# Reordering of the expert-weight staging, the expert padding writes and the residual reload in a decoder layer with mixture-of-experts

A Trainium2 kernel in raw Bass, reviewed for correctness before it was run.

## The reference

~~~python
import numpy as np
import jax
import jax.numpy as jnp
def _softmax(x, axis=-1):
    return jax.nn.softmax(x, axis=axis)
def _gelu(x):
    return jax.nn.gelu(x, approximate=True)
def _silu(x):
    return jax.nn.silu(x)
def _sigmoid(x):
    return jax.nn.sigmoid(x)
def _layernorm(x, axis=-1, eps=1e-05):
    m = jnp.mean(x, axis=axis, keepdims=True)
    v = jnp.var(x, axis=axis, keepdims=True)
    return (x - m) / jnp.sqrt(v + eps)
def _scatter_add(tgt, idx, src, axis=0):
    return tgt.at[idx].add(src)
def _segment_sum(src, seg, n):
    return jax.ops.segment_sum(src, seg, n)
kernel_name = 'mk_decoder_postln_d1_seqx_r4_56aba6'
def setup_inputs(seed: int=0):
    np.random.seed(seed)
    _w = jnp.asarray
    def _rec_inputs():
        import jax
        import jax.numpy as jnp
        _rk = jax.random.key(seed)
        x = 7.22e-05 + 1 * jax.random.normal(jax.random.fold_in(_rk, 1), (16, 256, 256), jnp.float32)
        _lenS = 256 - jax.random.randint(jax.random.fold_in(_rk, 7), (16,), 0, max(1, 256 // 4) + 1, jnp.int32)
        _lenS2 = 120 - jax.random.randint(jax.random.fold_in(_rk, 8), (16,), 0, max(1, 120 // 4) + 1, jnp.int32)
        _ctx_1024P = jax.random.normal(jax.random.fold_in(_rk, 11), (16, 16, 256), jnp.float32)
        _ctx_1024c = jax.random.dirichlet(jax.random.fold_in(_rk, 511), 0.3 * jnp.ones((16,), jnp.float32), (16, 120))
        _ctx_1024t = jnp.einsum('bsk,bkd->bsd', _ctx_1024c, _ctx_1024P)
        _ctx_1024t = _ctx_1024t * jax.lax.rsqrt(jnp.mean(jnp.square(_ctx_1024t)) + 1e-12) * 0.953939
        ctx_1024 = -4.77421e-07 + 0.031248 * (_ctx_1024t + 0.3 * jax.random.normal(jax.random.fold_in(_rk, 611), (16, 120, 256), jnp.float32))
        return (x, ctx_1024)
    x, ctx_1024 = _rec_inputs()
    def _L0_attn_setup():
        import jax, jax.numpy as jnp
        import numpy as np
        EMBED = 256
        HEADS = 16
        HEAD_DIM = EMBED // HEADS
        RANK = 8
        ALPHA = 16
        SCALE_LORA = ALPHA / RANK
        def _lora_linear(x, W, b, A, B):
            return x @ W.T + b + SCALE_LORA * (x @ A.T @ B.T)
        key = jax.random.key(seed)
        ks = jax.random.split(key, 17)
        d = {'x': jax.random.normal(ks[0], (2, 512, EMBED), dtype=jnp.float32)}
        names = ['q', 'k', 'v', 'o']
        i = 1
        for n in names:
            d[f'W{n}'] = jax.random.normal(ks[i], (EMBED, EMBED), dtype=jnp.float32) * 0.02
            i += 1
            d[f'b{n}'] = jnp.zeros((EMBED,), dtype=jnp.float32)
            d[f'A{n}'] = jax.random.normal(ks[i], (RANK, EMBED), dtype=jnp.float32) * 0.02
            i += 1
            d[f'B{n}'] = jax.random.normal(ks[i], (EMBED, RANK), dtype=jnp.float32) * 0.02
            i += 1
        return d
    _L0_attn_all = _L0_attn_setup()
    _L0_attn_in = {k: v for k, v in _L0_attn_all.items() if k in ('Wq', 'bq', 'Aq', 'Bq', 'Wk', 'bk', 'Ak', 'Bk', 'Wv', 'bv', 'Av', 'Bv', 'Wo', 'bo', 'Ao', 'Bo')}
    del _L0_attn_all
    def _L0_xattn_setup():
        import jax, jax.numpy as jnp
        import numpy as np
        E, T, H, F = (8, 256, 256, 1024)
        key = jax.random.key(seed)
        k1, k2, k3 = jax.random.split(key, 3)
        x = jax.random.normal(k1, (E, T, H), dtype=jnp.float32)
        w1 = jax.random.normal(k2, (E, F, H), dtype=jnp.float32) * (1.0 / np.sqrt(H))
        w2 = jax.random.normal(k3, (E, F, H), dtype=jnp.float32) * (1.0 / np.sqrt(F))
        return {'x': x, 'w1': w1, 'w2': w2}
    _L0_xattn_all = _L0_xattn_setup()
    _L0_xattn_in = {k: v for k, v in _L0_xattn_all.items() if k in ()}
    del _L0_xattn_all
    def _L0_ffn_setup():
        import jax, jax.numpy as jnp
        import numpy as np
        TOP_K = 2
        key = jax.random.key(seed)
        k1, k2, k3, k4 = jax.random.split(key, 4)
        B, T, C, E = (4, 512, 256, 8)
        x = jax.random.normal(k1, (B, T, C), dtype=jnp.float32)
        Wg = jax.random.normal(k2, (C, E), dtype=jnp.float32) * 0.02
        W1 = jax.random.normal(k3, (E, C, 4 * C), dtype=jnp.float32) * 0.02
        W2 = jax.random.normal(k4, (E, 4 * C, C), dtype=jnp.float32) * 0.02
        return {'x': x, 'Wg': Wg, 'W1': W1, 'W2': W2}
    _L0_ffn_all = _L0_ffn_setup()
    _L0_ffn_in = {k: v for k, v in _L0_ffn_all.items() if k in ('Wg', 'W1', 'W2')}
    del _L0_ffn_all
    return {'x': x, 'ctx_1024': ctx_1024, 'L0_attn_Wq': _L0_attn_in['Wq'], 'L0_attn_bq': _L0_attn_in['bq'], 'L0_attn_Aq': _L0_attn_in['Aq'], 'L0_attn_Bq': _L0_attn_in['Bq'], 'L0_attn_Wk': _L0_attn_in['Wk'], 'L0_attn_bk': _L0_attn_in['bk'], 'L0_attn_Ak': _L0_attn_in['Ak'], 'L0_attn_Bk': _L0_attn_in['Bk'], 'L0_attn_Wv': _L0_attn_in['Wv'], 'L0_attn_bv': _L0_attn_in['bv'], 'L0_attn_Av': _L0_attn_in['Av'], 'L0_attn_Bv': _L0_attn_in['Bv'], 'L0_attn_Wo': _L0_attn_in['Wo'], 'L0_attn_bo': _L0_attn_in['bo'], 'L0_attn_Ao': _L0_attn_in['Ao'], 'L0_attn_Bo': _L0_attn_in['Bo'], 'L0_ffn_Wg': _L0_ffn_in['Wg'], 'L0_ffn_W1': _L0_ffn_in['W1'], 'L0_ffn_W2': _L0_ffn_in['W2']}
def reference(x, ctx_1024, L0_attn_Wq, L0_attn_bq, L0_attn_Aq, L0_attn_Bq, L0_attn_Wk, L0_attn_bk, L0_attn_Ak, L0_attn_Bk, L0_attn_Wv, L0_attn_bv, L0_attn_Av, L0_attn_Bv, L0_attn_Wo, L0_attn_bo, L0_attn_Ao, L0_attn_Bo, L0_ffn_Wg, L0_ffn_W1, L0_ffn_W2):
    import jax
    import jax.numpy as jnp
    def _L0_attn_ref(x, Wq, bq, Aq, Bq, Wk, bk, Ak, Bk, Wv, bv, Av, Bv, Wo, bo, Ao, Bo):
        import jax, jax.numpy as jnp
        import numpy as np
        EMBED = 256
        HEADS = 16
        HEAD_DIM = EMBED // HEADS
        RANK = 8
        ALPHA = 16
        SCALE_LORA = ALPHA / RANK
        def _lora_linear(x, W, b, A, B):
            return x @ W.T + b + SCALE_LORA * (x @ A.T @ B.T)
        N, S, _ = x.shape
        Q = _lora_linear(x, Wq, bq, Aq, Bq).reshape(N, S, HEADS, HEAD_DIM)
        K = _lora_linear(x, Wk, bk, Ak, Bk).reshape(N, S, HEADS, HEAD_DIM)
        V = _lora_linear(x, Wv, bv, Av, Bv).reshape(N, S, HEADS, HEAD_DIM)
        energy = jnp.einsum('nqhd,nkhd->nhqk', Q, K) / jnp.sqrt(jnp.float32(HEAD_DIM))
        attn = jax.nn.softmax(energy, axis=-1)
        out = jnp.einsum('nhqk,nkhd->nqhd', attn, V).reshape(N, S, EMBED)
        return _lora_linear(out, Wo, bo, Ao, Bo)
    def _L0_xattn_ref(x, w1, w2):
        import jax, jax.numpy as jnp
        import numpy as np
        E, T, H, F = (8, 256, 256, 1024)
        h = jnp.einsum('eth,efh->etf', x, w1)
        g = jax.nn.gelu(h, approximate=True)
        out = jnp.einsum('etf,efh->eth', g, w2)
        return out
    def _L0_ffn_ref(x, Wg, W1, W2):
        import jax, jax.numpy as jnp
        import numpy as np
        TOP_K = 2
        B, T, C = x.shape
        E = W1.shape[0]
        xf = x.reshape(-1, C)
        N = xf.shape[0]
        gate = jax.nn.softmax(xf @ Wg, axis=-1)
        top_w, top_i = jax.lax.top_k(gate, TOP_K)
        top_w = top_w / (top_w.sum(axis=-1, keepdims=True) + 1e-09)
        h = jnp.maximum(jnp.einsum('nc,ecf->nef', xf, W1), 0.0)
        y = jnp.einsum('nef,efc->nec', h, W2)
        comb = jnp.zeros((N, E), dtype=xf.dtype).at[jnp.arange(N)[:, None], top_i].add(top_w)
        out = jnp.einsum('nec,ne->nc', y, comb)
        return out.reshape(B, T, C)
    x = _layernorm(x + _L0_attn_ref(x, L0_attn_Wq, L0_attn_bq, L0_attn_Aq, L0_attn_Bq, L0_attn_Wk, L0_attn_bk, L0_attn_Ak, L0_attn_Bk, L0_attn_Wv, L0_attn_bv, L0_attn_Av, L0_attn_Bv, L0_attn_Wo, L0_attn_bo, L0_attn_Ao, L0_attn_Bo), axis=-1)
    x = _layernorm(x + _L0_xattn_ref(x, ctx_1024, ctx_1024), axis=-1)
    x = _layernorm(x + _L0_ffn_ref(x, L0_ffn_Wg, L0_ffn_W1, L0_ffn_W2), axis=-1)
    return x
_drawn_inputs = setup_inputs
def setup_inputs(seed=0):
    import zlib
    import numpy as np
    out = dict(_drawn_inputs(seed))
    spreads = {'L0_attn_bq': (0.0, 0.8),
     'L0_attn_bk': (0.0, 2.0),
     'L0_attn_bv': (0.0, 0.1),
     'L0_attn_bo': (0.0, 0.365)}
    factors = {'L0_attn_Wq': 8.0,
     'L0_attn_Aq': 8.0,
     'L0_attn_Bq': 8.0,
     'L0_attn_Wk': 8.0,
     'L0_attn_Ak': 8.0,
     'L0_attn_Bk': 8.0,
     'L0_attn_Wv': 6.314,
     'L0_attn_Av': 8.0,
     'L0_attn_Bv': 8.0,
     'L0_attn_Ao': 8.0,
     'L0_attn_Bo': 8.0}
    for name, (base, spread) in spreads.items():
        noise = np.random.default_rng([zlib.crc32(name.encode()), seed]).standard_normal(out[name].shape)
        drawn = base * np.exp(spread * noise) if base else spread * noise
        out[name] = jnp.asarray(drawn.astype(out[name].dtype))
    for name, factor in factors.items():
        out[name] = (out[name] * factor).astype(out[name].dtype)
    return out
~~~

## The kernel before

This version passed the check below.

Parts that the change does not touch are left out, as marked.

~~~python
import concourse.bass as bass
from concourse import mybir
from contextlib import ExitStack
class Chain:
    def __init__(self, eng, sem, piece, steps):
        self.eng, self.sem, self.base, self.steps, self.n = eng, sem, piece * steps, steps, 0
    def __call__(self, ins, wait=None):
        self.n += 1
        assert self.n <= self.steps
        ins.then_inc(self.sem, 1)
        if wait:
            wait(self.eng, (self.sem, self.base + self.n))
        else:
            self.eng.wait_ge(self.sem, self.base + self.n)
    def end(self):
        assert self.n == self.steps, (self.n, self.steps)
class Stages:
    def __init__(self, i, batches):
        self.next = 0 <= i + 1 < batches
        self.cur = 0 <= i < batches
        self.post = 0 <= i - 1 < batches
        self.cross = 0 <= i - 2 < batches
        self.send = 0 <= i - 3 < batches
def decoder_layer(nc, x, xT, ctx, ctxT, WqT, WkT, WvT, WoT, Aq, Ak, Av, Ao, BqT, BkT, BvT, BoT,
# ... lines 25 to 27 left out
    ALU, ACT, AX = mybir.AluOpType, mybir.ActivationFunctionType, mybir.AxisListType
    ds = bass.ds
    P = 128
    NB, T, C = x.shape
    S2 = ctx.shape[1]
    R = Aq.shape[0]
    LORA = 2.0
    D = 16
    H = C // D
    KC, TC = C // P, T // P
    HG = 4
    G = H // HG
    HR = P // HG
    MROW = 4 * D
    KROWS = MROW + 2
    E, F = W1.shape[0], W1.shape[2]
    FC = F // P
    N = NB * T
    NT = N // P
    ET = 256
    ETC = ET // P
    CAP = N + ET
    TILES = (2 * N + E * (ET - 1)) // ET
    ROW = C + 2
    DROP = 2 * N
    EPS = 1e-5
    XS, WS = 4.0, 16.0
    EXP_MASK, EXP_ONE = 0x7F800000, 1 << 23
    CUM = 288
    GELU_LEAST = -50.0
    GELU_A, GELU_C = 0.044715, 0.7978845608028654
# ... lines 59 to 63 left out
    q_parts = nc.dram_tensor("q_parts", [H, 3, D, T], F32, kind="Internal").ap()
    k_parts = nc.dram_tensor("k_parts", [H, 2, D, T], F32, kind="Internal").ap()
    x2_rows = nc.dram_tensor("x2_rows", [N, C], F32, kind="Internal").ap()
    sent = nc.dram_tensor("sent", [E * CAP, ROW], F32, kind="Internal").ap()
    mixed = nc.dram_tensor("mixed", [2 * N, C], F32, kind="Internal").ap()
# ... lines 69 to 71 left out
    with es:
        def sem(name):
            return es.enter_context(nc.semaphore(name))
        def pb(name):
            return es.enter_context(nc.psum_tensor(name, [P, 512], F32))
# ... lines 77 to 100 left out
        STAGES = 3
# ... lines 102 to 188 left out
        S = [pb(f"S{i}") for i in range(2)]
        ST = [pb(f"ST{i}") for i in range(2)]
        PV = [pb(f"PV{i}") for i in range(2)]
        M = [pb(f"M{i}") for i in range(2)]
        HB = [S[0], S[1], ST[0], ST[1]]
        YB, XB = PV, M[0]
# ... lines 195 to 255 left out
        x2T_copied = sem("x2T_copied")
        x2_stored = sem("x2_stored")
        lg_done = sem("lg_done")
        lg_copied = sem("lg_copied")
        choice = sem("choice")
        cum_copied = sem("cum_copied")
        seat_chain = sem("seat_chain")
        rows_sent = sem("rows_sent")
        post_const = sem("post_const")
        table = sem("table")
        pad_sent = sem("pad_sent")
        gating = sem("gating")
        gate_exp = sem("gate_exp")
        tile_loaded = sem("tile_loaded")
        turned = sem("turned")
        xs_high_done = sem("xs_high_done")
        xs_low_done = sem("xs_low_done")
        up_done = sem("up_done")
        hid_high = sem("hid_high")
        hid_low = sem("hid_low")
        down_done = sem("down_done")
        meta_chain = sem("meta_chain")
        dest_ready = sem("dest_ready")
        y_copied = sem("y_copied")
        y_sent = sem("y_sent")
        fin_loaded = [sem(f"fin_loaded{i}") for i in range(2)]
        fx_loaded = sem("fx_loaded")
        fin_chain = sem("fin_chain")
        fin_scale = sem("fin_scale")
        fin_ready = sem("fin_ready")
        fin_stored = [sem(f"fin_stored{i}") for i in range(2)]
        AHEAD = 2
        FOLDS = 4
        CHOICE_STEPS, SEAT_STEPS, TABLE_STEPS = 6, 5, 14
        GELU_STEPS, SIGMOID_STEPS, STAT_STEPS, SCALE_STEPS = 3, 3, 2, 3
        FIN_STEPS = 2 + STAT_STEPS
# ... lines 292 to 295 left out
        def pipeline(eng, body):
            for i in range(-1, 4):
                body(i, Stages(i, NB))
            with eng.Fori(0, NB - 5, 1) as n:
                body(n + 4, Stages(4, NB))
            for i in range(NB - 1, NB + 3):
                body(i, Stages(i, NB))
        def wait_apart(eng, *waits):
            values = [(s, v if isinstance(v, int) else eng.to_reg(v)) for s, v in waits]
            eng.wait_ge(const_ready, 1)
            for s, value in values:
                wait(eng, s, value)
        def at(v, n):
            return v[n] if isinstance(n, int) else v[ds(n, 1)][0]
        def row_of(t, n):
            return t[:, n, :] if isinstance(n, int) else t[:, ds(n, 1), :].rearrange("p a n -> p (a n)")
        def min_of(n):
            return min(n, NB) if isinstance(n, int) else n
        def scored(i, g, st):
            return (i, g + AHEAD, st.cur) if g < G - AHEAD else (i + 1, g + AHEAD - G, st.next)
        @block.sync
        def _(sp):
            for w_sb, w in ((wq, WqT), (wk, WkT), (wv, WvT)):
                sp.dma_start(w_sb[:, :, :], w.rearrange("(k p) n -> p k n", p=P)).then_inc(lora_loaded, 16)
            sp.dma_start(bqk[:, 0, :], bq).then_inc(lora_loaded, 16)
            sp.dma_start(bqk[:, 1, :], bk).then_inc(lora_loaded, 16)
            sp.dma_start(bv_all[:, :], bv.rearrange("(a n) -> a n", a=1).to_broadcast([P, C])).then_inc(lora_loaded, 16)
            sp.dma_start(wg[:, :, :], Wg.rearrange("(k p) e -> p k e", p=P)).then_inc(lora_loaded, 16)
            for n, a in enumerate((Aq, Ak, Av)):
                sp.dma_start(lora_a[:, n, :], a).then_inc(lora_loaded, 16)
            for n, b in enumerate((BqT, BkT, BvT, BoT)):
                sp.dma_start(lora_b[:, n, :], b).then_inc(lora_loaded, 16)
            sp.wait_ge(const_ready, 1)
            wo_v = WoT.rearrange("(g j d) n -> j d g n", g=G, j=HG)
            for j in range(HG):
                sp.dma_start(wo[j * HR:j * HR + D, :, :], wo_v[j]).then_inc(wo_loaded, 16)
            sp.dma_start(wo[D:D + 1, 0, :], bo.rearrange("(a n) -> a n", a=1)).then_inc(wo_loaded, 16)
            sp.dma_start(lora_ao[:, :, :].rearrange("r g (j z) -> r (g j) z", z=HR)[:, :, 0:D],
                         Ao.rearrange("r (h d) -> r h d", d=D)).then_inc(wo_loaded, 16)
            for e in range(E):
                if e >= STAGES:
                    sp.wait_ge(low_done, 2 * (e - STAGES + 1))
                sp.dma_start(stage[e % STAGES][:, 0, :].rearrange("p (k f) -> p k f", k=KC), w1_e[e]).then_inc(stage_loaded[e % STAGES], 16)
                sp.dma_start(stage[e % STAGES][:, 1, :].rearrange("p (k f) -> p k f", k=FC), w2_e[e]).then_inc(stage_loaded[e % STAGES], 16)
            sp.wait_ge(low_done, 2 * E)
            sp.wait_ge(scale_done, E + 1)
            sp.wait_ge(fold_done, FOLDS)
            def body(i, st):
                b = i + 1
                if st.next:
                    wait(sp, v_proj, b)
                    sp.dma_start(xT_sb[:, :, :], at(x_ch, b)).then_inc(xT_loaded, 16)
                if st.post:
                    wait(sp, x1_ready, i - 1)
                    sp.dma_start(x_sb[:, :, :], at(x_tok, i - 1)).then_inc(x_loaded, 16)
                    wait(sp, h_done, i - 1)
                    sp.dma_start(cT[:, :, :], at(ctx_ch, i - 1)).then_inc(cT_loaded, 16)
                if st.cross:
                    wait(sp, xo_done, i - 2)
                    sp.dma_start(cr[:, :], at(ctx, i - 2)).then_inc(cr_loaded, 16)
                for g in range(G):
                    if st.next and g < KC:
# ... lines 358 to 362 left out
                    if g == 2 and st.cross:
                        sp.wait_ge(x2_ready, i - 1)
                        x2_v = x2_rows.rearrange("(b c p) n -> b p c n", p=P, c=TC)
                        sp.dma_start(at(x2_v, i - 2), x2[:, :, 0:C]).then_inc(x2_stored, 16)
                    if st.next:
                        wait_apart(sp, (part_sent[g // 2], 80 * (b + 1)), (st_done, H * i + HG * (g + 1)))
                        hd = slice(g * HG, (g + 1) * HG)
                        for dst, row, src in ((qs, 0, q_rows[0:2 * D, hd]), (qs, 2 * D, q_rows[D:3 * D, hd]),
                                              (ks, 0, k_rows[:, hd]), (ks, 2 * D, k_rows[:, hd])):
                            sp.dma_start(dst[row:row + 2 * D, g, :, :].bitcast(F32), src).then_inc(slot_loaded[g], 16)
            pipeline(sp, body)
            def load_tile(t):
                row = sp.value_load(tab[0:1, 1, t:t + 1] if isinstance(t, int) else tab[0:1, 1, ds(t, 1)],
                                    min_val=0, max_val=E * CAP - ET)
                sp.dma_start(xt[:, :, :], sent[ds(row, ET), :].rearrange("(c p) n -> p c n", p=P)).then_inc(tile_loaded, 16)
            sp.wait_ge(x2_stored, 16 * NB)
            sp.wait_ge(rows_sent, 64 * NB)
            sp.dma_start(fx[:, :, :], x2_rows.rearrange("(c p) n -> p c n", p=P)).then_inc(fx_loaded, 16)
            sp.wait_ge(table, TABLE_STEPS)
            sp.wait_ge(pad_sent, 16 * E)
            load_tile(0)
            with sp.Fori(0, TILES - 1, 1) as t:
                sp.wait_ge(turned, t + 1)
                sp.wait_ge(meta_chain, 2 * t + 1)
                load_tile(t + 1)
            sp.wait_ge(y_sent, 16 * ETC * TILES)
            fin_y = [mixed[k * N:(k + 1) * N, :].rearrange("(b c p) n -> b p c n", p=P, c=TC) for k in range(2)]
            def load_fin(n, q):
                b = n * 2 + q
                for k in range(2):
                    sp.dma_start(fy[q][:, k, :, :], at(fin_y[k], b)).then_inc(fin_loaded[q], 16)
            load_fin(0, 0)
            load_fin(0, 1)
            with sp.Fori(0, NB // 2 - 1, 1) as n:
                for q in range(2):
                    sp.wait_ge(fin_chain, FIN_STEPS * (n * 2 + q) + 2)
                    load_fin(n + 1, q)
            for q in range(2):
                sp.wait_ge(fin_stored[q], 16 * NB // 2)
        @block.gpsimd
        def _(pool):
# ... lines 404 to 408 left out
            g.memset(one_col[:, :], 1.0)
            g.iota(iota_e[:, :], pattern=[[1, E]], base=0, channel_multiplier=0, allow_small_or_imprecise_dtypes=True)
            g.iota(count[:, :], pattern=[[CAP, E]], base=0, channel_multiplier=0, allow_small_or_imprecise_dtypes=True)
            g.iota(token[:, :], pattern=[[P, TC]], base=0, channel_multiplier=1, allow_small_or_imprecise_dtypes=True)
            g.memset(wo[:, :, :], 0.0).then_inc(pool_consts, 1)
            pool.wait_ge(pool_consts, 1)
            g.memset(ones_2[:, :], 1.0).then_inc(pool_consts, 1)
            pool.wait_ge(pool_consts, 2)
            g.memset(lora_ao[:, :, :], 0.0).then_inc(const_ready, 1)
            pool.wait_ge(const_ready, 1)
            g.affine_select(out=ident[:, :], in_=ident[:, :], compare_op=ALU.not_equal, fill=1.0,
                            base=0, pattern=[[-1, P]], channel_multiplier=1)
            g.affine_select(out=before[:, :], in_=before[:, :], compare_op=ALU.is_gt, fill=0.0,
                            base=0, pattern=[[1, P]], channel_multiplier=-1).then_inc(const_ready, 1)
            pool.wait_ge(low_done, 2 * E)
            pool.wait_ge(scale_done, E + 1)
            pool.wait_ge(fold_done, FOLDS)
            g.memset(ks[MROW:KROWS, :, :, :].bitcast(F32), 1.0).then_inc(rows_const, 1)
            pool.wait_ge(rows_const, 1)
            g.memset(va[:, :, :, D:HR], 1.0).then_inc(rows_const, 1)
            pool.wait_ge(rows_const, 2)
            def body(i, st):
                if st.cross:
                    wait_apart(pool, (h_copied, i - 1), (mrow_zero, G * min_of(i + 1)))
                    link = Chain(pool, gelu_in, i - 2, GELU_STEPS)
                    link(g.tensor_scalar(hu, hu, 1.0, None, ALU.add), wait_apart)
                    link(g.tensor_tensor(hu, hu, hv, ALU.mult), wait_apart)
                    link(g.tensor_scalar(hu, hu, GELU_LEAST, None, ALU.max), wait_apart)
                    wait_apart(pool, (sigmoid, SIGMOID_STEPS * (i - 1)))
                    g.tensor_tensor(hv, hu, hv, ALU.mult).then_inc(gelu_out, 1)
                    wait_apart(pool, (gelu_out, i - 1))
                for gr in range(G):
                    if st.next:
                        wait_apart(pool, (st_done, H * i + HG * (gr + 1)))
                        g.memset(qs[MROW:KROWS, gr, :, :].bitcast(F32), 0.0).then_inc(mrow_zero, 1)
                    if gr == 0 and st.send:
                        wait_apart(pool, (seat_chain, SEAT_STEPS * (i - 2)))
                        for k in range(2):
                            for c in range(TC):
                                g.indirect_dma_start(
                                    out=sent, out_offset=bass.IndirectOffsetOnAxis(seat_i[:, k, c:c + 1], 0),
                                    in_=x2[:, c, :], in_offset=None).then_inc(rows_sent, 16)
            pipeline(pool, body)
            pool.wait_ge(rows_sent, 64 * NB)
            g.memset(pad[:, :, :], 0.0).then_inc(post_const, 1)
            pool.wait_ge(post_const, 1)
            g.memset(pad[:, :, C:C + 1], float(DROP))
            g.memset(ones_e[:, :], 1.0)
            g.iota(fulls[:, :], pattern=[[ET, N // ET]], base=0, channel_multiplier=0, allow_small_or_imprecise_dtypes=True)
            g.iota(tau[:, :], pattern=[[1, TILES]], base=0, channel_multiplier=0,
                   allow_small_or_imprecise_dtypes=True).then_inc(post_const, 1)
            pool.wait_ge(table, TABLE_STEPS)
            pool.wait_ge(post_const, 2)
            for e in range(E):
                row = pool.value_load(cnt_i[0:1, e:e + 1], min_val=0, max_val=E * CAP - ET)
                pool.dma_start(sent[ds(row, ET), :].rearrange("(c p) n -> p c n", p=P), pad[:, :, :]).then_inc(pad_sent, 16)
            with pool.Fori(0, TILES, 1) as t:
                wait_apart(pool, (y_copied, t + 1), (dest_ready, t + 1))
                for c in range(ETC):
                    g.indirect_dma_start(
                        out=mixed, out_offset=bass.IndirectOffsetOnAxis(dest[:, c:c + 1], 0),
                        in_=ys[:, c, :], in_offset=None, bounds_check=2 * N - 1, oob_is_err=False).then_inc(y_sent, 16)
        @block.scalar
        def _(act):
            a = nc.scalar
            a.preload_act_table_set("natural_log_exp_and_others")
            for e in range(E):
                act.wait_ge(scale_done, e + 1)
                for w in range(2):
                    a.activation(w_high[w][:, e, :], stage[e % STAGES][:, w, :], ACT.Identity,
                                 scale=winv[:, 2 * e + w:2 * e + w + 1]).then_inc(high_done, 1)
            def norm_scale(link, stats, log_var, minus, to):
                a.activation(minus, stats[:, :, 0:1], ACT.Copy, scale=-1.0)
# ... lines 482 to 493 left out
            def body(i, st):
                b = i + 1
                for g in range(G):
# ... lines 497 to 529 left out
                    if g == 1 and st.cross:
                        act.wait_ge(ln2_stats, STAT_STEPS * (i - 1))
                        norm_scale(Chain(act, ln2_scale, i - 2, SCALE_STEPS), mv[:, 1], lnv[:, 1], neg[:, 1], rstd[:, 1])
                        wait(act, x2_stored, 16 * (i - 2))
                        wait(act, rows_sent, 64 * (i - 2))
                        for c in range(TC):
# ... lines 536 to 562 left out
            def turn(t):
                act.wait_ge(turned, t + 1)
                a.activation(xs[0][:, :, :].rearrange("p k t -> p (k t)"), XB[:, :], ACT.Copy, scale=XS).then_inc(xs_high_done, 1)
            def tile(t, more):
                for q in range(FC // 2):
                    act.wait_ge(up_done, FC // 2 * t + q + 1)
                    a.activation(hs[0][:, 2 * q:2 * q + 2, :].rearrange("p f t -> p (f t)"), HB[q][:, :], ACT.Relu).then_inc(hid_high, 1)
                if more:
# ... lines 571 to 576 left out
            turn(0)
            tile(0, True)
            with act.Fori(0, TILES - 2, 1) as t:
                tile(t + 1, True)
            tile(TILES - 1, False)
            out_v = out.rearrange("b (c p) n -> b p c n", p=P)
            def fin(n, q):
# ... lines 584 to 586 left out
                for c in range(TC):
                    a.activation(fo[q][:, c, :], row_of(fx, 2 * (2 * n + q) + c), ACT.Identity, bias=frs[:, q, c, 1:2],
                                 scale=frs[:, q, c, 0:1]).then_inc(fin_ready, 1)
                act.wait_ge(fin_ready, TC * (2 * n + q + 1))
                act.dma_start(at(out_v, 2 * n + q), fo[q][:, :, :]).then_inc(fin_stored[q], 16)
            for q in range(2):
                fin(0, q)
            with act.Fori(0, NB // 2 - 1, 1) as n:
                for q in range(2):
                    fin(n + 1, q)
        @block.vector
        def _(dve):
            v = nc.vector
            dve.wait_ge(lora_loaded, 16 * 14)
            dve.wait_ge(wo_loaded, 16 * 6)
            for n, w_sb in enumerate((wq, wk, wv)):
                dve.wait_ge(lora_done, n + 1)
                flat = w_sb[:, :, :].rearrange("p k n -> p (k n)")
                last = v.scalar_tensor_tensor(flat, (S[0], S[1], ST[0])[n][:, :], LORA, flat, ALU.mult, ALU.add)
                if n:
                    last.then_inc(fold_done, 1)
                else:
                    link = Chain(dve, fold_chain, 0, 1)
                    link(last)
                    v.tensor_scalar(flat, flat, float(D) ** -0.5, None, ALU.mult)
                    v.tensor_scalar(bqk[:, 0, :], bqk[:, 0, :], float(D) ** -0.5, None, ALU.mult).then_inc(fold_done, 1)
            dve.wait_ge(lora_done, 4)
            for n, bank in enumerate((ST[1], PV[0])):
                flat = wo[:, 2 * n:2 * n + 2, :].rearrange("p k n -> p (k n)")
                last = v.scalar_tensor_tensor(flat, bank[:, :], LORA, flat, ALU.mult, ALU.add)
            last.then_inc(fold_done, 1)
            def greatest(e):
                dve.wait_ge(stage_loaded[e % STAGES], 32 * (e // STAGES + 1))
                v.tensor_reduce(absmax[:, :], stage[e % STAGES][:, :, :], AX.X, ALU.max, apply_absolute_value=True).then_inc(absmax_done, 1)
            def low_parts(e):
                for w in range(2):
                    dve.wait_ge(high_done, 2 * e + w + 1)
                    v.scalar_tensor_tensor(w_low[w][:, e, :], stage[e % STAGES][:, w, :], winv[:, 2 * e + w:2 * e + w + 1],
                                           w_high[w][:, e, :], ALU.mult, ALU.subtract).then_inc(low_done, 1)
            greatest(0)
            for e in range(E):
                link = Chain(dve, diag_chain, e, 1)
                dve.wait_ge(absmax_turned, e + 1)
                link(v.tensor_reduce(peak[:, :], M[0][0:2, 0:P], AX.X, ALU.max))
                v.tensor_scalar(diag[:, :], ident[0:2, 0:2], peak[:, 0:1], None, ALU.mult).then_inc(diag_done, 1)
                if e + 1 < E:
                    greatest(e + 1)
                dve.wait_ge(peak_spread, e + 1)
                link = Chain(dve, scale_chain, e, 2)
                pw = wpow[:, 2 * e:2 * e + 2]
                link(v.tensor_scalar(pw, M[1][:, 0:2], 2.0 ** -60, None, ALU.max))
                link(v.tensor_scalar(pw.bitcast(I32), pw.bitcast(I32), EXP_MASK, None, ALU.bitwise_and))
                v.tensor_scalar(winv[:, 2 * e:2 * e + 2].bitcast(I32), pw.bitcast(I32), -1.0, float((254 + 4) * EXP_ONE),
                                ALU.mult, ALU.add).then_inc(scale_done, 1)
                if e:
                    low_parts(e - 1)
            low_parts(E - 1)
            pw_v = wpow[:, :].rearrange("p (e w) -> p e w", w=2)
            v.scalar_tensor_tensor(yscale[:, :], pw_v[:, :, 0], 1.0 / (XS * WS * WS), pw_v[:, :, 1],
                                   ALU.mult, ALU.mult).then_inc(scale_done, 1)
            def norm_stats(eng_sem, piece, z, which, z_done, z_count, part):
                if part == 0:
                    wait_apart(dve, (z_done, z_count))
                    for c in range(TC):
                        last = v.bn_stats(bn[:, which, c, :], z[:, c, :])
                else:
# ... lines 653 to 664 left out
            def divide(piece, pair):
                dve.wait_ge(den_inverse, piece + 1)
                flat = on[:, pair:pair + 2, :].rearrange("p g t -> p (g t)")
                v.tensor_tensor(flat, PV[pair // 2][:, :], flat, ALU.mult).then_inc(norm_done, 1)
            def choose(i):
                dve.wait_ge(lg_copied, i - 1)
                c0 = ds((i - 2) * TC, TC) if not isinstance(i, int) else slice((i - 2) * TC, (i - 1) * TC)
                wait(dve, rows_sent, 64 * (i - 2))
                link = Chain(dve, choice, i - 2, CHOICE_STEPS)
# ... lines 674 to 719 left out
            def body(i, st):
                b = i + 1
                for g in range(G):
                    sb_, sg, s_on = scored(i, g, st)
                    for j in range(HG):
# ... lines 725 to 732 left out
                        if s_on:
                            dve.wait_ge(s_done, H * sb_ + HG * sg + j + 1)
                            v.tensor_reduce(mx[:, :, j], S[j % 2][:, :].rearrange("p (c t) -> p c t", c=TC), AX.X,
                                            ALU.max, negate=True).then_inc(max_done, 1)
                    if s_on:
                        dve.wait_ge(max_done, H * sb_ + HG * (sg + 1))
                        wait(dve, mT_done, G * sb_ + sg)
                        link = Chain(dve, msplit, G * sb_ + sg, 2)
                        link(v.tensor_copy(mm[:, :, 0:HG], mx[:, :, :]))
                        v.tensor_tensor(mm[:, :, HG:2 * HG], mx[:, :, :], mm[:, :, 0:HG].bitcast(F32), ALU.subtract).then_inc(msplit, 1)
                    if g == 3 and st.cross:
                        choose(i)
# ... lines 745 to 748 left out
                    if g < KC and st.next:
                        dve.wait_ge(qk_high, KC * b + g + 1)
                        for n in range(2):
                            last = v.scalar_tensor_tensor(part[:, 2 * n + 1, :], M[0][:, n * T:(n + 1) * T], bqk[:, n, g:g + 1],
                                                          part[:, 2 * n, :].bitcast(F32), ALU.add, ALU.subtract)
                        last.then_inc(qk_low, 1)
                    if g == 3 and st.next:
                        dve.wait_ge(v_proj, b + 1)
                        wait(dve, pv_done, G * b)
                        for c in range(TC):
                            last = v.tensor_tensor(va[:, c, :, 0:D], M[0][:, c * C:(c + 1) * C].rearrange("p (h d) -> p h d", d=D),
                                                   bv_all[:, :].rearrange("p (h d) -> p h d", d=D), ALU.add)
                        last.then_inc(v_ready, 1)
            pipeline(dve, body)
            dve.wait_ge(post_const, 2)
            link = Chain(dve, table, 0, TABLE_STEPS)
            link(v.scalar_tensor_tensor(num[:, :], iota_e[:, :], -float(CAP), count[:, :], ALU.mult, ALU.add))
            link(v.tensor_tensor(over[:, :, :], num[:, :].unsqueeze(2).to_broadcast([P, E, N // ET]),
                                 fulls[:, :].unsqueeze(1).to_broadcast([P, E, N // ET]), ALU.is_gt))
            link(v.tensor_reduce(tiles_of[:, :], over[:, :, :], AX.X, ALU.add))
            link(v.tensor_tensor_scan(last_of[:, :], ones_e[:, :], tiles_of[:, :], 0.0, ALU.mult, ALU.add))
            link(v.tensor_tensor(base_of[:, :], tiles_of[:, :], last_of[:, :], ALU.subtract))
            link(v.tensor_scalar(base_of[:, :], base_of[:, :], float(ET), None, ALU.mult))
            link(v.scalar_tensor_tensor(base_of[:, :], iota_e[:, :], float(CAP), base_of[:, :], ALU.mult, ALU.add))
            link(v.tensor_scalar(num[:, 0:1], last_of[:, E - 1:E], -1.0, None, ALU.add))
            link(v.tensor_scalar(tau[:, :], tau[:, :], num[:, 0:1], None, ALU.min))
            link(v.tensor_tensor(by_e[:, :, :], last_of[:, :].unsqueeze(1).to_broadcast([P, TILES, E]),
                                 tau[:, :].unsqueeze(2).to_broadcast([P, TILES, E]), ALU.is_le))
            link(v.tensor_reduce(tile_e[:, :], by_e[:, :, :], AX.X, ALU.add))
            v.tensor_copy(tab[:, 0, :], tile_e[:, :])
            link(v.tensor_tensor(by_e[:, :, :], iota_e[:, :].unsqueeze(1).to_broadcast([P, TILES, E]),
                                 tile_e[:, :].unsqueeze(2).to_broadcast([P, TILES, E]), ALU.is_equal))
            v.tensor_copy(cnt_i[:, :], count[:, :])
            v.tensor_tensor(by_e[:, :, :], by_e[:, :, :], base_of[:, :].unsqueeze(1).to_broadcast([P, TILES, E]),
                            ALU.mult).then_inc(gating, 1)
            dve.wait_ge(gating, 1)
            link(v.tensor_reduce(tile_row[:, :], by_e[:, :, :], AX.X, ALU.add))
            link(v.scalar_tensor_tensor(tab[:, 1, :], tau[:, :], float(ET), tile_row[:, :], ALU.mult, ALU.add))
            link.end()
            def spread(t):
                return t.unsqueeze(2).to_broadcast([P, NT, E])
            def gating_weights():
# ... lines 791 to 795 left out
                for k in range(2):
                    v.tensor_tensor(chosen[:, k], iota_e[:, :].unsqueeze(1).to_broadcast([P, NT, E]), spread(picked[:, k, :]), ALU.is_equal)
                link(v.tensor_reduce(gmax[:, :], logits[:, :, :], AX.X, ALU.max))
                link(v.tensor_tensor(gate[:, :, :], logits[:, :, :], spread(gmax[:, :]), ALU.subtract))
                dve.wait_ge(gate_exp, 1)
                link(v.tensor_reduce(gsum[:, :], gate[:, :, :], AX.X, ALU.add))
                link(v.reciprocal(gsum[:, :], gsum[:, :]))
                link(v.tensor_tensor(gate[:, :, :], gate[:, :, :], spread(gsum[:, :]), ALU.mult))
                for k in range(2):
                    last = v.tensor_tensor(gprod[:, k, :, :], chosen[:, k, :, :], gate[:, :, :], ALU.mult)
                link(last)
                link(v.tensor_reduce(weight[:, :, :], gprod[:, :, :, :], AX.X, ALU.add))
                link(v.scalar_tensor_tensor(gsum[:, :], weight[:, 0, :], 1e-9, weight[:, 1, :], ALU.add, ALU.add))
                link(v.reciprocal(gsum[:, :], gsum[:, :]))
# ... lines 810 to 816 left out
            def turn(t):
                dve.wait_ge(xs_high_done, t + 1)
                v.scalar_tensor_tensor(xs[1][:, :, :].rearrange("p k t -> p (k t)"), XB[:, :], XS,
                                       xs[0][:, :, :].rearrange("p k t -> p (k t)"), ALU.mult, ALU.subtract).then_inc(xs_low_done, 1)
            def halves(t):
                dve.wait_ge(tile_loaded, 16 * (t + 1))
# ... lines 823 to 827 left out
            def tile(t, more):
                halves(t)
                for q in range(FC // 2):
                    dve.wait_ge(hid_high, FC // 2 * t + q + 1)
                    v.scalar_tensor_tensor(hs[1][:, 2 * q:2 * q + 2, :].rearrange("p f t -> p (f t)"), HB[q][:, :], 0.0,
                                           hs[0][:, 2 * q:2 * q + 2, :].rearrange("p f t -> p (f t)"),
                                           ALU.max, ALU.subtract).then_inc(hid_low, 1)
                wait(dve, y_sent, 16 * ETC * t)
                v.tensor_tensor(dest[:, :], other[:, :], meta_next[:, :, 0], ALU.add).then_inc(dest_ready, 1)
                if more:
                    turn(t + 1)
            turn(0)
            tile(0, True)
            with dve.Fori(0, TILES - 2, 1) as t:
                tile(t + 1, True)
            tile(TILES - 1, False)
            def fin(n, q):
                dve.wait_ge(fin_loaded[q], 32 * (n + 1))
                wait(dve, fin_scale, SCALE_STEPS * (2 * n + q - 1))
                link = Chain(dve, fin_chain, 2 * n + q, FIN_STEPS)
                for k in range(2):
                    for c in range(TC):
                        z = row_of(fx, 2 * (2 * n + q) + c)
                        w_col = weight[:, k, ds(2 * (2 * n + q) + c, 1)]
                        last = v.scalar_tensor_tensor(z, fy[q][:, k, c, :], w_col, z, ALU.mult, ALU.add)
                    link(last, wait_apart)
                for c in range(TC):
                    last = v.bn_stats(fbn[:, q, c, :], row_of(fx, 2 * (2 * n + q) + c))
                link(last, wait_apart)
                for c in range(TC):
                    last = v.bn_aggr(fmv[:, q, c, :], fbn[:, q, c, :])
                link(last)
                link.end()
            dve.wait_ge(fx_loaded, 16)
            for q in range(2):
                fin(0, q)
            with dve.Fori(0, NB // 2 - 1, 1) as n:
                for q in range(2):
                    fin(n + 1, q)
        @block.tensor
        def _(pe):
            mmul = nc.tensor.matmul
            pe.wait_ge(lora_loaded, 16 * 14)
            pe.wait_ge(wo_loaded, 16 * 6)
            for n in range(3):
                for k in range(KC):
                    last = mmul((S[0], S[1], ST[0])[n][:, k * C:(k + 1) * C], lora_a[:, n, k * P:(k + 1) * P], lora_b[:, n, :],
                                start=True, stop=True)
                last.then_inc(lora_done, 1)
            for g in range(G):
                last = mmul((ST[1], PV[0])[g // 2][:, g % 2 * C:(g % 2 + 1) * C], lora_ao[:, g, :], lora_b[:, 3, :],
                            start=True, stop=True)
            last.then_inc(lora_done, 1)
            pe.wait_ge(const_ready, 2)
            for e in range(E):
                pe.wait_ge(absmax_done, e + 1)
                nc.tensor.transpose(M[0][0:2, 0:P], absmax[:, :], ident[:, :]).then_inc(absmax_turned, 1)
                pe.wait_ge(diag_done, e + 1)
                mmul(M[1][:, 0:2], ones_2[:, :], diag[:, :], start=True, stop=True).then_inc(peak_spread, 1)
            def mixing_bank_free(i, g):
                if g == 0:
# ... lines 889 to 1031 left out
            pipeline(pe, body)
            pe.wait_ge(low_done, 2 * E)
            pe.wait_ge(high_done, 2 * E)
            def turn(t):
                pe.wait_ge(tile_loaded, 16 * (t + 1))
                wait(pe, xs_low_done, t)
                for k in range(KC):
                    for c in range(ETC):
                        last = nc.tensor.transpose(XB[:, k * ET + c * P:k * ET + (c + 1) * P], xt[:, c, k * P:(k + 1) * P], ident[:, :])
                last.then_inc(turned, 1)
            def tile(t, more):
                e = pe.value_load(tab[0:1, 0, t:t + 1] if isinstance(t, int) else tab[0:1, 0, ds(t, 1)], min_val=0, max_val=E - 1)
# ... lines 1044 to 1057 left out
                for f in range(FC):
                    if f % 2 == 0:
                        pe.wait_ge(hid_low, FC // 2 * t + f // 2 + 1)
                    for c in range(ETC):
                        for n, (w, hp) in enumerate(((w_high[1], hs[0]), (w_high[1], hs[1]), (w_low[1], hs[0]))):
# ... lines 1063 to 1071 left out
def kernel(x, ctx_1024, L0_attn_Wq, L0_attn_bq, L0_attn_Aq, L0_attn_Bq, L0_attn_Wk, L0_attn_bk, L0_attn_Ak,
# ... lines 1073 to 1076 left out
    from concourse.bass_utils import run_bass_kernel_spmd
    def turned(a):
        return np.ascontiguousarray(np.swapaxes(np.asarray(a), -1, -2))
    def columns(a):
# ... lines 1081 to 1091 left out
    args = [nc.dram_tensor(k, a.shape, mybir.dt.from_np(a.dtype), kind="ExternalInput").ap() for k, a in arrays.items()]
    out = nc.dram_tensor("out", x.shape, mybir.dt.float32, kind="ExternalOutput").ap()
# ... lines 1094 to 1097 left out
~~~

## The change

The change fills idle time at both ends of the layer. The first expert's weights are loaded and their maxima taken before the LoRA weights arrive, and in the expert loop `greatest(e + 1)` is taken after `low_parts(e - 1)`. The padding rows of each expert are written from the sync queue as soon as the final counts are known, instead of from the Pool queue after the whole tile table. The one large reload of `x2_rows` into `fx` becomes one piece per batch, issued between the first sixteen tile loads so that it no longer delays tile 0.

~~~diff
--- before.py
+++ after.py
@@ -262,8 +262,9 @@
         seat_chain = sem("seat_chain")
         rows_sent = sem("rows_sent")
         post_const = sem("post_const")
         table = sem("table")
+        counted = sem("counted")
         pad_sent = sem("pad_sent")
         gating = sem("gating")
         gate_exp = sem("gate_exp")
         tile_loaded = sem("tile_loaded")
@@ -314,8 +315,12 @@
         def scored(i, g, st):
             return (i, g + AHEAD, st.cur) if g < G - AHEAD else (i + 1, g + AHEAD - G, st.next)
         @block.sync
         def _(sp):
+            def load_stage(e):
+                for w, (w_e, chunks) in enumerate(((w1_e, KC), (w2_e, FC))):
+                    sp.dma_start(stage[e % STAGES][:, w, :].rearrange("p (k f) -> p k f", k=chunks), w_e[e]).then_inc(stage_loaded[e % STAGES], 16)
+            load_stage(0)
             for w_sb, w in ((wq, WqT), (wk, WkT), (wv, WvT)):
                 sp.dma_start(w_sb[:, :, :], w.rearrange("(k p) n -> p k n", p=P)).then_inc(lora_loaded, 16)
             sp.dma_start(bqk[:, 0, :], bq).then_inc(lora_loaded, 16)
             sp.dma_start(bqk[:, 1, :], bk).then_inc(lora_loaded, 16)
@@ -331,13 +336,13 @@
                 sp.dma_start(wo[j * HR:j * HR + D, :, :], wo_v[j]).then_inc(wo_loaded, 16)
             sp.dma_start(wo[D:D + 1, 0, :], bo.rearrange("(a n) -> a n", a=1)).then_inc(wo_loaded, 16)
             sp.dma_start(lora_ao[:, :, :].rearrange("r g (j z) -> r (g j) z", z=HR)[:, :, 0:D],
                          Ao.rearrange("r (h d) -> r h d", d=D)).then_inc(wo_loaded, 16)
-            for e in range(E):
-                if e >= STAGES:
-                    sp.wait_ge(low_done, 2 * (e - STAGES + 1))
-                sp.dma_start(stage[e % STAGES][:, 0, :].rearrange("p (k f) -> p k f", k=KC), w1_e[e]).then_inc(stage_loaded[e % STAGES], 16)
-                sp.dma_start(stage[e % STAGES][:, 1, :].rearrange("p (k f) -> p k f", k=FC), w2_e[e]).then_inc(stage_loaded[e % STAGES], 16)
+            for e in range(1, STAGES):
+                load_stage(e)
+            for e in range(STAGES, E):
+                sp.wait_ge(low_done, 2 * (e - STAGES + 1))
+                load_stage(e)
             sp.wait_ge(low_done, 2 * E)
             sp.wait_ge(scale_done, E + 1)
             sp.wait_ge(fold_done, FOLDS)
             def body(i, st):
@@ -374,18 +379,28 @@
             def load_tile(t):
                 row = sp.value_load(tab[0:1, 1, t:t + 1] if isinstance(t, int) else tab[0:1, 1, ds(t, 1)],
                                     min_val=0, max_val=E * CAP - ET)
                 sp.dma_start(xt[:, :, :], sent[ds(row, ET), :].rearrange("(c p) n -> p c n", p=P)).then_inc(tile_loaded, 16)
-            sp.wait_ge(x2_stored, 16 * NB)
+            sp.wait_ge(counted, 1)
+            sp.wait_ge(post_const, 2)
             sp.wait_ge(rows_sent, 64 * NB)
-            sp.dma_start(fx[:, :, :], x2_rows.rearrange("(c p) n -> p c n", p=P)).then_inc(fx_loaded, 16)
+            for e in range(E):
+                row = sp.value_load(cnt_i[0:1, e:e + 1], min_val=0, max_val=E * CAP - ET)
+                sp.dma_start(sent[ds(row, ET), :].rearrange("(c p) n -> p c n", p=P), pad[:, :, :]).then_inc(pad_sent, 16)
             sp.wait_ge(table, TABLE_STEPS)
             sp.wait_ge(pad_sent, 16 * E)
             load_tile(0)
-            with sp.Fori(0, TILES - 1, 1) as t:
+            sp.wait_ge(x2_stored, 16 * NB)
+            fx_v = x2_rows.rearrange("(b c p) n -> b p c n", p=P, c=TC)
+            with sp.Fori(0, NB, 1) as t:
                 sp.wait_ge(turned, t + 1)
                 sp.wait_ge(meta_chain, 2 * t + 1)
                 load_tile(t + 1)
+                sp.dma_start(fx[:, ds(t * TC, TC), :], at(fx_v, t)).then_inc(fx_loaded, 16)
+            with sp.Fori(0, TILES - 1 - NB, 1) as n:
+                sp.wait_ge(turned, n + NB + 1)
+                sp.wait_ge(meta_chain, 2 * (n + NB) + 1)
+                load_tile(n + NB + 1)
             sp.wait_ge(y_sent, 16 * ETC * TILES)
             fin_y = [mixed[k * N:(k + 1) * N, :].rearrange("(b c p) n -> b p c n", p=P, c=TC) for k in range(2)]
             def load_fin(n, q):
                 b = n * 2 + q
@@ -456,13 +471,8 @@
             g.memset(ones_e[:, :], 1.0)
             g.iota(fulls[:, :], pattern=[[ET, N // ET]], base=0, channel_multiplier=0, allow_small_or_imprecise_dtypes=True)
             g.iota(tau[:, :], pattern=[[1, TILES]], base=0, channel_multiplier=0,
                    allow_small_or_imprecise_dtypes=True).then_inc(post_const, 1)
-            pool.wait_ge(table, TABLE_STEPS)
-            pool.wait_ge(post_const, 2)
-            for e in range(E):
-                row = pool.value_load(cnt_i[0:1, e:e + 1], min_val=0, max_val=E * CAP - ET)
-                pool.dma_start(sent[ds(row, ET), :].rearrange("(c p) n -> p c n", p=P), pad[:, :, :]).then_inc(pad_sent, 16)
             with pool.Fori(0, TILES, 1) as t:
                 wait_apart(pool, (y_copied, t + 1), (dest_ready, t + 1))
                 for c in range(ETC):
                     g.indirect_dma_start(
@@ -596,8 +606,17 @@
                     fin(n + 1, q)
         @block.vector
         def _(dve):
             v = nc.vector
+            def greatest(e):
+                dve.wait_ge(stage_loaded[e % STAGES], 32 * (e // STAGES + 1))
+                v.tensor_reduce(absmax[:, :], stage[e % STAGES][:, :, :], AX.X, ALU.max, apply_absolute_value=True).then_inc(absmax_done, 1)
+            def low_parts(e):
+                for w in range(2):
+                    dve.wait_ge(high_done, 2 * e + w + 1)
+                    v.scalar_tensor_tensor(w_low[w][:, e, :], stage[e % STAGES][:, w, :], winv[:, 2 * e + w:2 * e + w + 1],
+                                           w_high[w][:, e, :], ALU.mult, ALU.subtract).then_inc(low_done, 1)
+            greatest(0)
             dve.wait_ge(lora_loaded, 16 * 14)
             dve.wait_ge(wo_loaded, 16 * 6)
             for n, w_sb in enumerate((wq, wk, wv)):
                 dve.wait_ge(lora_done, n + 1)
@@ -614,24 +633,13 @@
             for n, bank in enumerate((ST[1], PV[0])):
                 flat = wo[:, 2 * n:2 * n + 2, :].rearrange("p k n -> p (k n)")
                 last = v.scalar_tensor_tensor(flat, bank[:, :], LORA, flat, ALU.mult, ALU.add)
             last.then_inc(fold_done, 1)
-            def greatest(e):
-                dve.wait_ge(stage_loaded[e % STAGES], 32 * (e // STAGES + 1))
-                v.tensor_reduce(absmax[:, :], stage[e % STAGES][:, :, :], AX.X, ALU.max, apply_absolute_value=True).then_inc(absmax_done, 1)
-            def low_parts(e):
-                for w in range(2):
-                    dve.wait_ge(high_done, 2 * e + w + 1)
-                    v.scalar_tensor_tensor(w_low[w][:, e, :], stage[e % STAGES][:, w, :], winv[:, 2 * e + w:2 * e + w + 1],
-                                           w_high[w][:, e, :], ALU.mult, ALU.subtract).then_inc(low_done, 1)
-            greatest(0)
             for e in range(E):
                 link = Chain(dve, diag_chain, e, 1)
                 dve.wait_ge(absmax_turned, e + 1)
                 link(v.tensor_reduce(peak[:, :], M[0][0:2, 0:P], AX.X, ALU.max))
                 v.tensor_scalar(diag[:, :], ident[0:2, 0:2], peak[:, 0:1], None, ALU.mult).then_inc(diag_done, 1)
-                if e + 1 < E:
-                    greatest(e + 1)
                 dve.wait_ge(peak_spread, e + 1)
                 link = Chain(dve, scale_chain, e, 2)
                 pw = wpow[:, 2 * e:2 * e + 2]
                 link(v.tensor_scalar(pw, M[1][:, 0:2], 2.0 ** -60, None, ALU.max))
@@ -639,8 +647,10 @@
                 v.tensor_scalar(winv[:, 2 * e:2 * e + 2].bitcast(I32), pw.bitcast(I32), -1.0, float((254 + 4) * EXP_ONE),
                                 ALU.mult, ALU.add).then_inc(scale_done, 1)
                 if e:
                     low_parts(e - 1)
+                if e + 1 < E:
+                    greatest(e + 1)
             low_parts(E - 1)
             pw_v = wpow[:, :].rearrange("p (e w) -> p e w", w=2)
             v.scalar_tensor_tensor(yscale[:, :], pw_v[:, :, 0], 1.0 / (XS * WS * WS), pw_v[:, :, 1],
                                    ALU.mult, ALU.mult).then_inc(scale_done, 1)
@@ -759,8 +769,9 @@
                             last = v.tensor_tensor(va[:, c, :, 0:D], M[0][:, c * C:(c + 1) * C].rearrange("p (h d) -> p h d", d=D),
                                                    bv_all[:, :].rearrange("p (h d) -> p h d", d=D), ALU.add)
                         last.then_inc(v_ready, 1)
             pipeline(dve, body)
+            v.tensor_copy(cnt_i[:, :], count[:, :]).then_inc(counted, 1)
             dve.wait_ge(post_const, 2)
             link = Chain(dve, table, 0, TABLE_STEPS)
             link(v.scalar_tensor_tensor(num[:, :], iota_e[:, :], -float(CAP), count[:, :], ALU.mult, ALU.add))
             link(v.tensor_tensor(over[:, :, :], num[:, :].unsqueeze(2).to_broadcast([P, E, N // ET]),
@@ -777,9 +788,8 @@
             link(v.tensor_reduce(tile_e[:, :], by_e[:, :, :], AX.X, ALU.add))
             v.tensor_copy(tab[:, 0, :], tile_e[:, :])
             link(v.tensor_tensor(by_e[:, :, :], iota_e[:, :].unsqueeze(1).to_broadcast([P, TILES, E]),
                                  tile_e[:, :].unsqueeze(2).to_broadcast([P, TILES, E]), ALU.is_equal))
-            v.tensor_copy(cnt_i[:, :], count[:, :])
             v.tensor_tensor(by_e[:, :, :], by_e[:, :, :], base_of[:, :].unsqueeze(1).to_broadcast([P, TILES, E]),
                             ALU.mult).then_inc(gating, 1)
             dve.wait_ge(gating, 1)
             link(v.tensor_reduce(tile_row[:, :], by_e[:, :, :], AX.X, ALU.add))
@@ -857,9 +867,9 @@
                 for c in range(TC):
                     last = v.bn_aggr(fmv[:, q, c, :], fbn[:, q, c, :])
                 link(last)
                 link.end()
-            dve.wait_ge(fx_loaded, 16)
+            dve.wait_ge(fx_loaded, 16 * NB)
             for q in range(2):
                 fin(0, q)
             with dve.Fori(0, NB // 2 - 1, 1) as n:
                 for q in range(2):
~~~

## The check

The check is the build for the chip, then a run in the instruction-level simulator with its race detector on. The run must end, and the outputs must be finite and agree with the reference within bounds. The ways it can end:

A. it passes
B. a data race: two accesses to the same memory (SBUF, PSUM or DRAM) that nothing orders, a PSUM bank conflict among them
C. a semaphore race: a wait that different increments can meet, or an increment or clear that is not ordered with a wait and can change what the wait sees
D. deadlock or hang: instructions wait on each other for ever, whether the build finds the cycle, the simulator stops, or the run times out
E. NaN or inf turns up in an output or on the way
F. wrong values: finite, but they differ from the reference by more than the check allows
G. a read of memory that was never written or still holds another tile's data, or an access out of bounds
H. the build refuses the kernel: no space, an operand or instruction that the hardware rules do not allow, or a check of the builder such as low-precision accumulation
I. the chip stops the program with an error

## The review, before the run

**Stage buffers.** `load_stage(0)` now comes first on SP. In the old order its only predecessor wait was `sp.wait_ge(const_ready, 1)`, and stage loads could already be in flight beside the LoRA buffers. So `stage[0]` cannot share space with those buffers. `stage_loaded[0]` reaches 32 from two DMAs. The next load into that slot, e=3, needs `low_done` ≥ 2, which comes after `greatest(0)`.

**Deadlock of the moved `greatest(e + 1)`.** Its load needs `low_done` ≥ 2(e−1), that is `low_parts` up to e−2. DVE has by then issued up to e−1, so the move only adds slack. PE waits for `absmax_done` e+2 only after it has finished expert e, and `peak_spread` for e does not depend on it. No cycle.

**`absmax`, M[0], M[1].** `greatest(e + 1)` follows the wait on `absmax_turned` e+1, so the transpose has read the old `absmax`. The next transpose into M[0] follows `absmax_done`, after DVE's reduction of M[0], which `link` waited for. M[1] is rewritten after the next `diag_done`, after both linked steps on `pw`. Safe. For `greatest(0)`, PE still does its LoRA matmuls first; those use S, ST and PV[0], not M.

**Padding.** `pad` is written by Pool. SP waits `post_const` 2, the same wait DVE already uses to cover several Pool writes with one increment. The indirect scatters into `sent` have landed (`rows_sent` 64·16 = 1024). Expert ranges are CAP = 4352 apart and a write covers 256 rows from the count, so the eight writes are disjoint. `load_tile(0)` waits for `pad_sent` 128. Pool no longer needs `table`: its loop waits on `y_copied` and `dest_ready`.

**Table count.** There are still 14 `link` calls; the removed `cnt_i` copy was not one. The two `by_e` operations stay separated by a linked wait.

**Tile loads.** TILES = (8192 + 2040)//256 = 39. Tile 0 is loaded outside, loop one loads 1..16, and loop two has 22 trips for 17..38. The waits become `n + NB + 1` and `2 * (n + NB) + 1`, matching the old formula.

**`fx`.** Piece t takes rows 256t + 128c + p into column block 2t+c, the same layout as `(c p) n -> p c n`. SP waits `x2_stored` 256 first. Sixteen DMAs raise `fx_loaded` by 256, and DVE waits for the full `16 * NB`, so a partial sum cannot satisfy it. The old load was issued before the tile loop and is read only after it, so sharing space with tile buffers is excluded. The DMA has a register offset on both sides, and the largest start, 30 plus 2, fits 32.

**`cnt_i`, the place of least trust.** `v.tensor_copy(cnt_i[:, :], count[:, :])` now stands before `dve.wait_ge(post_const, 2)`. That wait used to order DVE behind all of `rows_sent`, and through it behind `seat_chain` for the last batch.

- The copy now relies on DVE itself having waited for the last write of `count`. The Trainium skill's page "VectorE: DVE Perf Modes" says program order on this engine does not make a read after write safe. If the seat code, which is not shown, closes each step through `Chain.__call__` with its default wait, the wait is there. A tail that only increments, as `msplit` does, would leave the read open unless a later wait on DVE covers it.
- If `cnt_i` shared space with `x2` or `seat_i`, the last scatters could still be reading it. Pool's `rows_sent` wait before `memset(pad)` hints that some late buffers reuse pipeline space.

The chain idiom almost everywhere waits on its own last step, and a small count buffer need not be in reused space, so both are minor. SP's `counted` wait orders its `value_load` after the copy.

**Build.** Eight `value_load`s move from Pool to SP, which already did such loads. Registers should suffice. The pad write is plain F32 with no cast, so it is legal on the SP queue.

**Numerics.** No arithmetic changes. Counts are small integers, exact in fp32.

A 0.74, B 0.14, C 0.02, D 0.02, E 0.01, F 0.02, G 0.01, H 0.03, I 0.01

Forecast: A

## The result

The version passed the check.

## Which parts matter

Each of these was run through the same check:

- the change without its part at lines 335 to 380 (from `for e in range(E):`) of the kernel before: failed with a data race ("RaceCondition: Single-core race (core 0) / WRITE(stage0_102) without proper synchronization with prior op READ(stage0_102) which is DVE instruction #1, but this WRITE is only synchronized with DVE instructions through #0. The current op is SDMA packets on HWDGE queue of SP (qSPDynamicHW) engines 0,1,2,3,4,5,6,7,8,9,10,11,12,13,14,15 (#22 on engine 0). / Prior Instruction I-2181 : DVE TensorReduce wait:S[stage_loaded0]>=32 out=[dt.float32@absmax_108_set:[[2, 128], [1, 2]]] in=[dt.float32@stage0_102_set:[[4096, 128], [2048, 2], [1, 2048]]] op=AluOpType.max")
- the change without its part at lines 384 to 464 (from `with sp.Fori(0, TILES - 1, 1) as t:`) of the kernel before: failed with a data race ("RaceCondition: Single-core race (core 0) / WRITE(sent) without proper synchronization with prior op WRITE(sent) that updates pad_sent to 16, but this WRITE only waited on pad_sent >= 0. Both are SDMA packets (numbered per (queue, engine) ring, over the whole run, in the order their producers registered them): prior is packets on HWDGE queue of SP (qSPDynamicHW) engines 0,1,2,3,4,5,6,7,8,9,10,11,12,13,14,15 (#532 on engine 0); current is packets on SWDGE queue 0 (qPoolDynamic) engines 0,1,2,3,4,5,6,7,8,9,10,11,12,13,14,15 (#64 on engine 0): different DMA ")
- the change without its part at lines 600 to 626 (from `dve.wait_ge(lora_loaded, 16 * 14)`) of the kernel before: passed the check

## Why

The version passed the build and the race-checked run. What orders each risky place is mostly visible in the code, and two of the three runs with a part left out show what breaks first.

**Stage loads.** SP now loads expert 0 first, so the later loops must not load it again and must keep the reuse wait. `for e in range(1, STAGES)` starts at 1. The next loop waits `sp.wait_ge(low_done, 2 * (e - STAGES + 1))` before it reuses a slot.

The run without the part at lines 335 to 380 kept the old loop, which loads expert 0 a second time with no wait on `low_done`. It failed with a race: `WRITE(stage0_102)` against the DVE `TensorReduce` that reads that buffer. That part also holds the new padding writes, but the run stopped earlier, so it says nothing about them.

**Padding.** SP issues eight writes into `sent` after `counted`, `post_const` 2 and `rows_sent` 1024. Pool must therefore stop issuing its own.

The run without the part at lines 384 to 464 kept Pool's writes beside SP's. It failed with `WRITE(sent)` from the Pool queue unordered after the SP write "that updates pad_sent to 16". Nothing ordered the two copies of the same padding. The tile loads keep `sp.wait_ge(pad_sent, 16 * E)`, which is 128. Sharing SP's queue would not replace it: the Trainium skill's page "DMA: Bandwidth & Descriptors" says two DMAs on one queue are not ordered as write and read. Dropping that wait is not run.

**Early maximum.** The run without the part at lines 600 to 626 left `greatest(0)` behind the LoRA folds and passed. Its early position is therefore not needed for correctness.

**Moved `greatest(e + 1)`.** On DVE, `low_parts(e - 1)` now stands before `greatest(e + 1)`. The load for expert e+1 needs `low_done` at 2(e−1), which `low_parts(e - 2)` reached one trip earlier, so this wait closes no cycle. `absmax` is overwritten only after the wait on `absmax_turned` e+1.

A slip that put `low_parts(e - 2)` after `greatest(e + 1)` would hang at e=2. On DVE, `greatest(3)` would stand before `low_parts(0)` and wait for the stage load. SP would wait before that load for `low_done` 2, which only `low_parts(0)` gives. Not run.

**Tile loads and `fx`.** TILES is 10232 // 256 = 39. Tile 0 is loaded outside, 16 trips load tiles 1 to 16, and 22 trips load 17 to 38. Each trip waits for the same values of `turned` and `meta_chain` as the old formula. The 16 pieces of `fx` raise `fx_loaded` to 256, and DVE waits `16 * NB`. Had the wait stayed at 16, it would not itself have asked for the later pieces. Not run.

**`cnt_i`.** SP reads it only after `sp.wait_ge(counted, 1)`. The copy now stands before `dve.wait_ge(post_const, 2)`, so it needs an earlier wait on DVE that covers the last write of `count`. The detector reported nothing, but the seat code lies in lines left out, so the ordering line cannot be quoted. No run isolates this copy, the `counted` wait or the split of `fx`.

## On a chip

The pass leaves the speed gain, which is the purpose of the reordering, unmeasured. For the copy from `count` to `cnt_i`, the Trainium skill's page "VectorE: DVE Perf Modes" reports stale same-engine reads on silicon between two consecutive operations with no semaphore between them, and the line that waits is in code left out above.

## The review in hindsight

The forecast was right. The steps that decided it were the slot counts for the stage loads and the rule that `load_tile(0)` still waits for `pad_sent` 128. The recount of tiles, 1 to 16 and then 17 to 38, and of `fx_loaded` to 256 closed the split loops.

The two failing runs show that the stage and padding moves race while the old issue site remains; no run isolates `cnt_i`. The review rightly treated both moves as closed and gave the least trust to `cnt_i`. That doubt was fairly stated, since the seat code is left out, and it kept B at 0.14. The pass answers it as far as the race detector follows same-engine reads.

There is one small gap. Moving `load_stage(0)` ahead of `sp.wait_ge(const_ready, 1)` also removes its order behind Pool's first memsets. The review excluded only space shared with the LoRA buffers. It could have added that constants such as `ident`, `ones_2` and `wo` stay in use while the stage buffers are live, so they cannot share space with them.

## What to carry to other kernels

When a DMA is moved to an earlier place or another queue, check that its old issue site is gone: both failing runs above were races of a leftover second copy. When the first load of a rotating buffer is taken out of its loop, recount where the loop starts and which trips carry the reuse wait. Keep the completion wait between a DMA write and a later DMA read even when both move onto one queue, because the queue does not order them.
